# Gated quantised cross-attention product and top-two mixture-of-experts feed-forward with capacity

A Trainium2 kernel in raw Bass, and a series of changes to it. Each change is traced through the code, then its result is given.

The kernel first forms the attention product of each batch, adds it to `x_all`, normalises the rows and routes each row to two of eight experts with at most 640 rows each. SP moves weights and rows and transposes gathered slots, Pool gathers and scatters rows by index, PE multiplies, and ACT and DVE split values into fp16 high and low halves and combine the results. Each expert runs 16 first-layer tiles through two PSUM banks of `mm1[0]`, then the second layer, then adds its gated rows into `acc`, which Pool scatters back to the output. SBUF and PSUM regions are reused between the routing phase and the experts. Counting semaphores, many of them one increment per tile, order the five engines and the DMA transfers.

## The inputs

The reference program's inputs, by name, type and shape:

~~~text
x: float32 [4, 512, 512]
ctx_2048: float32 [4, 512, 512]
g_xattn: float32 [1]
g_ffn: float32 [1]
L0_ffn_Wg: float32 [512, 8]
L0_ffn_w1: float32 [8, 512, 2048]
L0_ffn_w2: float32 [8, 2048, 512]
~~~

## The kernel

This version passes the check below. Parts that the changes do not touch are left out, as marked.

~~~python
from contextlib import ExitStack
import concourse.bass as bass
from concourse import mybir
F32 = mybir.dt.float32
F16 = mybir.dt.float16
BF16 = mybir.dt.bfloat16
I32 = mybir.dt.int32
ALU = mybir.AluOpType
ACT = mybir.ActivationFunctionType
X = mybir.AxisListType.X
P = 128
B, T, D = 4, 512, 512
E, F = 8, 2048
S = B * T
C = 640
MT = T // P
NT = S // P
KD = D // P
NF = F // P
NS = C // P
WIDE = 512
FULL = WIDE // P
REST = C - WIDE
PART = 32
PARTS = REST // PART
ORDER = [0, 1, FULL, 2, 3]
EPS = 1e-5
FP8_MAX = 448.0
ACT_EPS, W_EPS = 1e-4, 1e-6
EXPONENT = 0x7F800000
HALF_BIAS = 0x1FC00000
SNAP = 2.0 ** 20 * (1.0 + 2.0 ** -6)
SNAP_MIN = 1.5 * 2.0 ** 14 * (1.0 + 2.0 ** -6)
JC = KD * MT
GROUPS = ((0, 8), (8, 12), (12, 16))
W1_TILES = (4, 8, 11, 13)
PEAK_LAG = 8
FIRST_NOTES = 8
NORMS = ((0, 4), (4, 8), (8, 12), (12, 15), (15, 16))
FIRST_KEPT = 6
W_TOP = 32.0
NORM_TOP = 1024.0
W_LEAST = 2.0 ** -100
NORM_LEAST = 2.0 ** -60
GATE_SCALE = 2.0 ** 14
SKIP = 4096.0
FREE_NOTES = 4
COPIES = 16
def need(eng, sem, value):
    if not isinstance(value, int) or value > 0:
        eng.wait_ge(sem, value)
def alone(eng, sem):
    eng.sem_inc(sem, 1)
class Chain:
    def __init__(self, eng, sem, base, steps):
        self.eng, self.sem, self.base, self.steps, self.n = eng, sem, base, steps, 0
    def step(self, ins):
        ins.then_inc(self.sem, 1)
        self.n += 1
        self.eng.wait_ge(self.sem, self.base + self.n)
    def end(self):
        assert self.n == self.steps, (self.n, self.steps)
def build(nc, x, ctx_in, g_xattn, g_ffn, wg, w1, w2, out, xsplit, lists):
    with ExitStack() as stack:
        def sb(name, shape, dt):
            return stack.enter_context(nc.sbuf_tensor(name, shape, dt))
        def ps(name, shape, dt):
            return stack.enter_context(nc.psum_tensor(name, shape, dt))
        def sem(name):
            return stack.enter_context(nc.semaphore(name))
# ... lines 71 to 83 left out
        KB = 256
        region = sb("region", [P, 102 * KB], F32)
        def cut(start_kib, kib, dt=F32):
            piece = region[:, start_kib * KB:(start_kib + kib) * KB]
            return piece if dt == F32 else piece.bitcast(dt)
# ... lines 89 to 113 left out
        def room(start_kib, kib, dt=F32):
            piece = rooms[:, start_kib * KB:(start_kib + kib) * KB]
            return piece if dt == F32 else piece.bitcast(dt)
# ... lines 117 to 154 left out
        goals = sb("goals", [P, 2, NT], I32)
        code_of = sb("code_of", [P, 2, NT], F32)
        unused = sb("unused", [P, 2, NT], F32)
        zeros = sb("zeros", [P, 2 * E * C // P], F32)
        here_gates = sb("here_gates", [P, 2, NT, E], F32)
        entries = sb("entries", [P, NS, 2], F32)
        slot_now = sb("slot_now", [P, NT], F32)
        found = sb("found", [P, NS, 3], F32)
        empty = sb("empty", [P, NS], F32)
        row_next = sb("row_next", [P, NS], I32)
        back_next = sb("back_next", [P, NS], I32)
        back_now = sb("back_now", [P, NS], I32)
        unscale_now = sb("unscale_now", [P, 2], F32)
        gate_now = sb("gate_now", [P, NS], F32)
        gate_rest = sb("gate_rest", [P, 2], F32)
        is_small = sb("is_small", [P, E], F32)
        top1 = sb("top1", [P, NF], F32)
        top2 = sb("top2", [P, KD], F32)
        peak = sb("peak", [P, 2], F32)
        spare = sb("spare", [P, 2], F32)
        peak_all = sb("peak_all", [P, 2], F32)
        unit = sb("unit", [P, 2], F32)
        w_scale = sb("w_scale", [P, 2], F32)
        w_unscale = sb("w_unscale", [P, 2], F32)
        above = cut(40, 4).rearrange("p (i e f) -> p i e f", i=NT, e=E)
        equal = cut(44, 4).rearrange("p (i e f) -> p i e f", i=NT, e=E)
        mm1 = [ps(f"mm1_{i}", [P, 2, 512], F32) for i in range(2)]
        mm2 = [ps(f"mm2_{i}", [P, D], F32) for i in range(2)]
        marks_ps = ps("marks_ps", [P, 512], F32)
        xT_ps = ps("xT_ps", [P, 2 * KD, P], F16)
        def products(f):
            return mm1[0][:, f % 2, :]
# ... lines 187 to 200 left out
        def group_of(i):
            return [i0 <= i < i1 for i0, i1 in GROUPS].index(True)
        def norm_of(i):
            return [i0 <= i < i1 for i0, i1 in NORMS].index(True)
        def logits_of(g):
            return late_logit_ps if g == 2 else logit_ps
        def xqT_of(b):
            return xqT[b % 2].rearrange("p (m k t) -> p m k t", m=MT, k=KD)
# ... lines 209 to 247 left out
        FIND_STEPS, SCALE_STEPS, NOW_STEPS = 1, 3, 5
        WF = NF // KD
        block = stack.enter_context(nc.Block())
        @block.sync
        def _(sp):
            for b in range(B):
                sp.dma_start(x_all[:, b * MT:(b + 1) * MT, :], x_t[:, b * MT:(b + 1) * MT, :]).then_inc(x_in[b], 16)
                sp.dma_start(ctx[b].rearrange("p (k n) -> p k n", k=KD), ctx_t[b]).then_inc(ctx_in_sem[b], 16)
            def first_w1():
                for k in range(KD):
                    sp.dma_start(w1_stage[:, k, :], w1_t[0, :, k, :]).then_inc(w1_in[k], 16)
            def first_w2():
                for k in range(KD):
                    sp.dma_start(w2_stage[:, WF * k:WF * (k + 1), :],
                                 w2_t[0, :, WF * k:WF * (k + 1), :]).then_inc(w2_in[k], 16)
            def store_split(b, h):
                sp.wait_ge(split_ready[b], h + 1)
                half = slice(h * MT // 2, (h + 1) * MT // 2)
                sp.dma_start(xsplit_t[b][:, half, :], xn_split[:, half, :, :].rearrange("p m h d -> p m (h d)")).then_inc(
                    q["split_out"], 16)
            def store_rows(b):
                sp.wait_ge(q["prod_read"], (b + 1) * MT)
                sp.dma_start(out_t[b], x_all[:, b * MT:(b + 1) * MT, :]).then_inc(q["rows_out"], 16)
            first_w1()
            sp.wait_ge(q["prod_done"], 2 * MT)
            first_w2()
            for b in range(B):
                store_split(b, 0)
                store_split(b, 1)
                store_rows(b)
            def turn_slots(n):
                sp.wait_ge(q["mm1_done"], n * NF)
                alone(sp, q["sp_passed"])
                for s in range(NS):
                    if s == FULL:
                        sp.wait_ge(q["rest_first"], n)
                        alone(sp, q["sp_passed"])
                        sp.wait_ge(q["rest_more"], n * (PARTS - 1))
                        alone(sp, q["sp_passed"])
                    sp.wait_ge(x_got[s], 16 * n + 16)
                    alone(sp, q["sp_passed"])
                    sp.dma_start_transpose(xT[:, :, s * P:(s + 1) * P], x_slots[:, s, :]).then_inc(xT_in[s], 16)
            def load_w1_part(e, k, after):
                sp.wait_ge(q["w1_lo"], after * KD + k + 1)
                if W1_TILES[k] > 0:
                    alone(sp, q["sp_passed"])
                    sp.wait_ge(q["mm1_done"], after * NF + W1_TILES[k])
                sp.dma_start(w1_stage[:, k, :], w1_t[e, :, k, :]).then_inc(w1_in[k], 16)
            def load_w2_part(e, k, after):
                sp.wait_ge(q["w2_lo"], after * NF + WF * (k + 1))
                sp.dma_start(w2_stage[:, WF * k:WF * (k + 1), :],
                             w2_t[e, :, WF * k:WF * (k + 1), :]).then_inc(w2_in[k], 16)
            sp.wait_ge(x_got[FULL], 16)
            sp.dma_start_transpose(xT[:, :, FULL * P:NS * P], x_slots[:, FULL, :]).then_inc(xT_in[FULL], 16)
            with nc.sync.Fori(0, E - 1) as e:
                for k in range(KD):
                    load_w1_part(e + 1, k, e)
                    load_w2_part(e + 1, k, e)
                turn_slots(e + 1)
        @block.gpsimd
        def _(pool):
            for t, v in ((eps4, 4.0 * EPS), (eps_row, 4.0 * D * D * EPS), (unit448, 1.0 / FP8_MAX), (ident32, 0.0), (ones32, 1.0), (ident16, 0.0),
                         (before, 0.0), (ones16, 1.0), (lower_e, 0.0), (spare, 0.0), (zeros, 0.0)):
                last = nc.gpsimd.memset(t[:], v)
            last.then_inc(q["const_base"], 1)
            pool.wait_ge(q["const_base"], 1)
            for t in (ident32, ident16):
                last = nc.gpsimd.affine_select(out=t[:, :], in_=t[:, :], compare_op=ALU.not_equal, fill=1.0, base=0,
                                               pattern=[[-1, P]], channel_multiplier=1)
                if t is ident32:
                    last.then_inc(q["ident_ready"], 1)
            nc.gpsimd.affine_select(out=before[:, :], in_=before[:, :], compare_op=ALU.is_ge, fill=1.0, base=0,
# ... lines 320 to 322 left out
            nc.gpsimd.iota(slot_iota[:, :], [[1, C]], base=1, channel_multiplier=0,
                           allow_small_or_imprecise_dtypes=True)
            nc.gpsimd.iota(first_code[:, :], [[C, E]], base=0, channel_multiplier=0,
                           allow_small_or_imprecise_dtypes=True)
            nc.gpsimd.iota(notes[:, :, :, 0], [[0, 2], [P, NT]], base=1, channel_multiplier=1,
                           allow_small_or_imprecise_dtypes=True)
            nc.gpsimd.iota(marks[:, :, 0], [[P, NT]], base=1, channel_multiplier=1,
                           allow_small_or_imprecise_dtypes=True).then_inc(q["consts"], 1)
            pool.dma_start(wg_sb[:, :, :], wg_t).then_inc(q["consts_in"], 16)
            pool.dma_start(lists_flat, zeros[:, :]).then_inc(q["zeros_in"], 16)
            def by_blocks(b, scales):
                parts = ctx[b].rearrange("p (j n) -> p j n", n=P)
                return nc.gpsimd.tensor_tensor(parts, parts, scales.unsqueeze(2).broadcast_to([P, JC, P]), ALU.mult)
            def context_up(b):
                pool.wait_ge(q["c_up_ready"], b + 1)
                by_blocks(b, c_up[:, b, :]).then_inc(c_upped[b], 1)
            def context_down(b):
                pool.wait_ge(q["c_rounded"], b + 1)
                by_blocks(b, c_deq[:, b, :]).then_inc(c_ready[b], 1)
# ... lines 342 to 373 left out
            def gather_x(n, first=False):
                pool.wait_ge(q["idx_ready"], n + 1)
                if not first:
                    for s in range(NS):
                        pool.wait_ge(xT_in[s], 16 * n)
                alone(pool, q["pool_passed"])
                for s in range(NS):
                    pool.indirect_dma_start(
                        x_slots[:, s, :], None, xsplit,
                        bass.IndirectOffsetOnAxis(ap=row_next[:, s:s + 1], axis=0)).then_inc(x_got[s], 16)
            def gather_acc():
                for s in range(NS):
                    pool.indirect_dma_start(
                        acc[:, s, :], None, out_rows,
                        bass.IndirectOffsetOnAxis(ap=row_next[:, s:s + 1], axis=0)).then_inc(acc_got[s], 16)
            def scatter(e, s):
                pool.wait_ge(q["combined"], e * NS + ORDER.index(s) + 2)
                alone(pool, q["pool_passed"])
                pool.indirect_dma_start(
                    out_rows, bass.IndirectOffsetOnAxis(ap=back_now[:, s:s + 1], axis=0), acc[:, s, :], None,
                    bounds_check=S - 1, oob_is_err=False).then_inc(rows_back[s], 16)
            def note_after(j):
                return (j - FREE_NOTES) * 5 // 9
            nc.gpsimd.partition_all_reduce(spare[:, 0:1], spare[:, 1:2], P, bass.bass_isa.ReduceOp.max)
            pool.wait_ge(q["split_out"], 32 * B)
            gather_x(0, first=True)
            pool.wait_ge(q["zeros_in"], 16)
            pool.wait_ge(q["notes_ready"], 1)
            pool.wait_ge(q["rows_out"], 16 * B)
            for i in range(NT):
                if i == FIRST_NOTES:
                    gather_acc()
                for w in range(2):
                    need(pool, q["mm1_done"], min(NF, note_after(2 * i + w)))
                    pool.indirect_dma_start(
                        lists, bass.IndirectOffsetOnAxis(ap=goals[:, w, i:i + 1], axis=0), notes[:, w, i, :], None,
                        bounds_check=E * C - 1, oob_is_err=False).then_inc(q["lists_out"], 16)
            pool.wait_ge(q["lists_out"], 16 * 2 * NT)
            pool.dma_start(entries[:, :, :], lists_t[0]).then_inc(q["entries_in"], 16)
            with nc.gpsimd.Fori(0, E - 1) as e:
                weight_peak(0, e + 1)
                pool.wait_ge(q["now_ready"], e * NOW_STEPS + 1)
                pool.dma_start(entries[:, :, :], lists_t[e + 1]).then_inc(q["entries_in"], 16)
                gather_x(e + 1)
# ... lines 418 to 430 left out
        def _(pe):
# ... lines 432 to 437 left out
            def spread_tops(b):
                pe.wait_ge(q["ctop_diag"], b + 1)
                pe.matmul(spread_ps, ones32[0:JC, :], c_most_diag, start=True, stop=True).then_inc(q["ctop_all"], 1)
            def turn_x(b, ms=range(MT)):
                for m in ms:
# ... lines 443 to 445 left out
                    for k in range(KD):
                        mm = pe.transpose(turn_xs[m % 2][:, k, :], xq[b % 2][:, (m * KD + k) * P:(m * KD + k + 1) * P],
                                          ident32[:, :])
                    mm.then_inc(q["xT_turned"], 1)
            def attend(b, ms=range(MT)):
                for m in ms:
                    i = b * MT + m
                    pe.wait_ge(q["xqT_ready"], i + 1)
                    pe.wait_ge(c_ready[b], 1)
                    need(pe, q["prod_read"], i - len(prod) + 1)
                    for k in range(KD):
                        mm = pe.matmul(prod[i % len(prod)], xqT_of(b)[:, m, k, :], ctx[b][:, k * T:(k + 1) * T],
                                       start=(k == 0), stop=(k == KD - 1))
                    mm.then_inc(q["prod_done"], 1)
            def turn_norm(b, ms=range(MT)):
                for m in ms:
                    i = b * MT + m
                    pe.wait_ge(q["xn_ready"], i + 1)
                    need(pe, q["xnT_ready"], i - 1)
                    for k in range(KD):
                        mm = pe.transpose(turn_ns[m % 2][:, k, :], xn[:, m, k * P:(k + 1) * P], ident32[:, :])
                    mm.then_inc(q["xnT_turned"], 1)
            def router(b, ms=range(MT)):
                for m in ms:
                    i = b * MT + m
                    g = group_of(i)
                    if g == 2:
                        pe.wait_ge(q["xqT_ready"], NT)
                    else:
                        pe.wait_ge(q["c_kept"], B)
                        need(pe, q["logits_read"], min(g, 2))
                    pe.wait_ge(q["xnT_ready"], i + 1)
                    if i == 0:
                        pe.wait_ge(q["consts_in"], 16)
                    bank = mm1[0][:, 1, :] if g >= 2 else spare_ps
                    for k in range(KD):
                        mm = pe.matmul(bank[:, i * E:(i + COPIES) * E], xnT[:, m, k, :],
                                       wg_sb[:, k, :].unsqueeze(1).broadcast_to([P, COPIES, E]),
                                       start=(k == 0), stop=(k == KD - 1), skip_group_check=True)
                    mm.then_inc(q["logits_done"], 1)
            def gram(j, k):
                pe.wait_ge((w1_in, w2_in)[j][k], 16)
                need(pe, q["sums_read"], j)
                data = (w1_stage[:, k, :], w2_stage[:, WF * k:WF * (k + 1), :].rearrange("p f d -> p (f d)"))[j]
                tops = data.bitcast(BF16).rearrange("p (c t) -> p c t", t=2)[:, :, 1]
                for c in range(NF):
                    piece = tops[:, c * P:(c + 1) * P]
                    mm = pe.matmul(gram_ps, piece, piece, start=(k == 0 and c == 0), stop=(k == KD - 1 and c == NF - 1),
                                   skip_group_check=True)
                mm.then_inc(q["grammed"], 1)
            def sums(j):
                pe.wait_ge(q["squared"], j + 1)
                pe.matmul(sums_ps, ones32[:, :], squares[:, j:j + 1], start=True, stop=True,
                          skip_group_check=True).then_inc(q["summed"], 1)
            def place(g):
                pe.wait_ge(q["chosen_ready"], g + 1)
                if g == 0:
                    pe.wait_ge(q["xqT_ready"], NT)
                else:
                    pe.wait_ge(q["place_read"], g)
                for j in range(*GROUPS[g]):
                    pe.matmul(place_ps[:, j, :], before[:, :], chosen16[:, j, :], start=(j == 0), stop=False,
                              skip_group_check=True)
                    mm = pe.matmul(place_ps[:, j + 1:NT + 1, :], ones16[:, :],
                                   chosen16[:, j:j + 1, :].broadcast_to([P, NT - j, E]), start=False,
                                   stop=(j == NT - 1), skip_group_check=True)
                mm.then_inc(q["placed"], 1)
            def find_rows(i0, i1):
                for i in range(i0, i1):
# ... lines 515 to 517 left out
                    for s in range(NS):
                        mm = pe.matmul(found_ps[:, s, 0:1], first_onehot(i)[:, s * P:(s + 1) * P], marks[:, i, 0:1],
                                       start=(i == 0 and s == 0), stop=(i == NT - 1), skip_group_check=True)
                    mm.then_inc(q["found_done"], 1)
            def turn_slots(s, into):
                pe.wait_ge(x_got[s], 16)
                if s >= 2:
                    pe.wait_ge(xT_in[s - 2], 16)
                for j in range(2 * KD):
                    mm = pe.transpose(into[:, j, :], x_slots[:, s, j * P:(j + 1) * P], ident16[:, :])
                mm.then_inc(q["turned_slots"], 1)
            turn_tops(0)
            spread_tops(0)
# ... lines 531 to 565 left out
            turn_norm(1, [0])
            router(0, [0, 1, 2])
            turn_norm(1, [1])
            turn_x(3, [1])
            router(0, [3])
            attend(3, [0])
            turn_norm(1, [2])
            router(1, [0])
            turn_norm(1, [3])
            router(1, [1, 2, 3])
            turn_x(3, [2])
            attend(3, [1, 2])
            turn_norm(2, [0])
            turn_x(3, [3])
            turn_norm(2, [1, 2])
            attend(3, [3])
            turn_norm(2, [3])
            router(2, [0, 1])
            place(0)
            sums(1)
            router(2, [2])
            turn_norm(3, [0])
            router(2, [3])
            turn_norm(3, [1])
            router(3, [0])
            turn_norm(3, [2])
            router(3, [1])
            place(1)
            turn_norm(3, [3])
            router(3, [2, 3])
            find_rows(0, 7)
            place(2)
            find_rows(7, 16)
# ... lines 599 to 602 left out
            PASSES = ((0, 0), (0, 1), (1, 0))
# ... lines 604 to 614 left out
            def first_rows():
                wide = F // PARTS
                for k in range(KD):
                    for wh, xh in PASSES:
                        for g in range(PARTS):
                            mm = pe.matmul(rest1_flat[PART * g:PART * (g + 1), :], xT[:, xh * KD + k, WIDE:WIDE + PART],
                                           w1_split[:, wh, k, wide * g:wide * (g + 1)],
                                           start=(k == 0 and wh + xh == 0), stop=(k == KD - 1 and wh == 1))
                return mm
# ... lines 624 to 628 left out
            def second(e, s, last, first=0, end=NF, extra=None):
                if first == 0:
                    pe.wait_ge(q["combined"], e * NS + (1 if s < 2 else ORDER.index(s - 2) + 2))
                for f in range(first, end):
                    if s == 0:
# ... lines 634 to 638 left out
                if end == NF:
                    mm.then_inc(q["mm2_done"], 1)
            def bump(name):
                pe.matmul(rest2[:, 0:E], ident16[:, :], ones16[:, 0:E], start=True, stop=True).then_inc(q[name], 1)
            def end_loop(name):
                pe.matmul(rest_idle, ident16[:, :], ones16[:, 0:E], start=True, stop=True).then_inc(q[name], 1)
            def no_rest(e, last):
                pe.wait_ge(q["rest2_read"], e + 1)
# ... lines 647 to 658 left out
            def small_rest(e, last):
# ... lines 660 to 664 left out
                for j in range(NF // PARTS):
                    for hh, wh in PASSES:
                        for g in range(PARTS):
                            f = g * (NF // PARTS) + j
                            mm = pe.matmul(rest2[PART * g:PART * (g + 1), :], hidden_rest[:, hh, f, 0, :],
                                           w2_split[:, wh, f, :], start=(j == 0 and hh + wh == 0),
                                           stop=(j == NF // PARTS - 1 and hh == 1))
                mm.then_inc(q["rest2_done"], 1)
            def large_rest(e, last):
                with nc.tensor.Fori(1, PARTS) as c:
# ... lines 675 to 685 left out
            def expert(e, last):
                for s in range(FULL):
                    pe.wait_ge(xT_in[s], 16 * e + 16)
                for f in range(NF):
                    pe.wait_ge(q["hidden_done"], e * NF + f + 1)
                    for k in range(KD):
                        for wh, xh in PASSES:
                            if f == 0 and wh + xh == 0:
                                pe.wait_ge(q["w1_hi"], e * KD + k + 1)
                            if f == 0 and wh == 1:
                                pe.wait_ge(q["w1_lo"], e * KD + k + 1)
                            mm = pe.matmul(products(f), w1_split[:, wh, k, f * P:(f + 1) * P], xT[:, xh * KD + k, 0:WIDE],
                                           start=(k == 0 and wh + xh == 0), stop=(k == KD - 1 and wh == 1))
                    mm.then_inc(q["mm1_done"], 1)
                    if f == 1:
                        load = pe.value_load(loads[0:1, bass.ds(e, 1)], min_val=0, max_val=S)
                second(e, 0, last)
                pe.wait_ge(xT_in[FULL], 16 * e + 16)
                with pe.If(load <= WIDE):
                    no_rest(e, last)
                with pe.Else():
                    some_rest(e, last)
                    with pe.If(load <= WIDE + PART):
                        small_rest(e, last)
                    with pe.Else():
                        large_rest(e, last)
                second(e, 2, last)
                second(e, 3, last)
# ... lines 714 to 718 left out
        def _(act):
            def x_tile(b, m):
                return x_all[:, b * MT + m, :]
# ... lines 722 to 745 left out
            def up(b, h):
                act.wait_ge(q["x_up_ready"], b + 1)
                by_parts(b, range(2 * h, 2 * h + 2), x_up).then_inc(x_upped[b], 1)
# ... lines 749 to 758 left out
            def context_up(b):
                act.wait_ge(q["c_up_ready"], b + 1)
                context_by_blocks(b, c_up).then_inc(c_upped[b], 1)
# ... lines 762 to 800 left out
            def copy_norm(b, ms):
                for m in ms:
                    need(act, q["logits_done"], (b - 1) * MT + m + 1)
                    act.wait_ge(q["xnT_turned"], b * MT + m + 1)
                    nc.scalar.activation(xnT[:, m, :, :], turn_ns[m % 2], ACT.Copy).then_inc(q["xnT_ready"], 1)
            def halve(b, h):
                need(act, q["split_out"], 32 * b)
# ... lines 808 to 810 left out
            def keep_logits(g):
                tiles = slice(*GROUPS[g])
                act.wait_ge(q["logits_done"], GROUPS[g][1])
                nc.scalar.activation(logits[:, tiles, :], logits_of(g)[:, tiles, :], ACT.Copy).then_inc(q["logits_read"], 1)
            def exponents():
                act.wait_ge(q["exp_in"], 1)
                nc.scalar.activation(prob[:, :, :], prob[:, :, :], ACT.Exp).then_inc(q["exp_out"], 1)
            def first_columns(s):
                act.wait_ge(q["turned_slots"], s + 1)
                nc.scalar.activation(xT[:, :, s * P:(s + 1) * P], xT_banks[s % 2][:, :, :],
                                     ACT.Copy).then_inc(xT_in[s], 16)
            act.dma_start(gains[:, 0:1], g_xattn.unsqueeze(0).broadcast_to([P, 1])).then_inc(q["gains_in"], 16)
            act.dma_start(gains[:, 1:2], g_ffn.unsqueeze(0).broadcast_to([P, 1])).then_inc(q["gains_in"], 16)
            gain()
            first_root(0)
# ... lines 826 to 929 left out
            keep_logits(2)
            exponents()
            first_columns(0)
            first_columns(1)
            first_columns(2)
            first_columns(3)
            def expert(e, last):
                for f in range(NF):
                    act.wait_ge(q["mm1_done"], e * NF + f + 1)
                    nc.scalar.activation(hidden[:, 0, f, 0:WIDE], products(f), ACT.Relu).then_inc(q["hidden_hi"], 1)
                    if f == 0:
                        act.wait_ge(q["scale2_ready"], e + 1)
                        act.wait_ge(q["rows_out"], 16 * B)
                    nc.scalar.activation(w2_split[:, 0, f, :], w2_stage[:, f, :], ACT.Copy,
                                         scale=w_scale[:, 1:2]).then_inc(q["w2_hi"], 1)
                for c in range(PARTS):
                    if c == 0:
                        act.wait_ge(q["rest_first"], e + 1)
                    else:
                        act.wait_ge(q["rest_more"], e * (PARTS - 1) + c)
                    act.wait_ge(q["rest_lo"], e * PARTS + c + 1)
                    nc.scalar.activation(rest_piece(0, c), rest1, ACT.Relu).then_inc(q["rest_hi"], 1)
                    if c == 0:
                        act.wait_ge(q["rest_turned"], e + 1)
                        act.wait_ge(q["rest_lo"], e * PARTS + 2)
                        for hh in range(2):
                            ins = nc.scalar.activation(
                                hidden_rest[:, hh, :, 0, :].rearrange("p (g j) c -> p g j c", g=PARTS),
                                rest_turns[:, hh, :, :].rearrange("p j (g c) -> p g j c", g=PARTS), ACT.Copy)
                        ins.then_inc(q["rest_kept"], 1)
                if not last:
                    for s in range(KD):
                        split_w1(e + 1, s)
# ... lines 963 to 966 left out
        def _(dve):
            V = nc.vector
# ... lines 969 to 972 left out
            def x_tile(b, m):
                return x_all[:, b * MT + m, :]
            def over(ap, n):
                return ap.unsqueeze(len(ap.shape)).broadcast_to(list(ap.shape) + [n])
            def blocks(ap):
                return ap.rearrange("p (j d) -> p j d", d=P)
# ... lines 979 to 1011 left out
            def context_top(b):
                dve.wait_ge(ctx_in_sem[b], 16)
                need(dve, q["ctop_turned"], b)
                V.tensor_reduce(c_top, blocks(ctx[b]), X, ALU.max, apply_absolute_value=True).then_inc(q["ctop"], 1)
            def context_most(b):
                dve.wait_ge(q["ctop_turned"], b + 1)
# ... lines 1018 to 1038 left out
            def snap_to(data, mag):
                prep.step(V.scalar_tensor_tensor(data, mag, SNAP_MIN, data, ALU.max, ALU.add))
            def snap_back(data, mag):
                return V.scalar_tensor_tensor(data, mag, SNAP_MIN, data, ALU.max, ALU.subtract)
# ... lines 1043 to 1083 left out
            def first_scale(j):
# ... lines 1085 to 1095 left out
                dve.wait_ge(q[f"scale{j + 1}_ready"], 1)
            def w_peak(n, j):
                parts = (top1, top2)[j]
                V.tensor_reduce(peak[:, j:j + 1], parts[:, :], X, ALU.max).then_inc(q[f"peak{j + 1}_in"], 1)
            def w_scales(n, j, steps):
                ch = Chain(dve, q["scaling"], steps, SCALE_STEPS)
                dve.wait_ge(q[f"peak{j + 1}_out"], n)
                u = unit[:, j:j + 1]
                ch.step(V.tensor_scalar(u, peak_all[:, j:j + 1], W_LEAST, None, ALU.max))
                ch.step(V.tensor_scalar(u.bitcast(I32), u.bitcast(I32), EXPONENT, None, ALU.bitwise_and))
                V.tensor_scalar(w_unscale[:, j:j + 1], u, 1.0 / W_TOP, None, ALU.mult)
                ch.step(V.reciprocal(w_scale[:, j:j + 1], u))
                V.tensor_scalar(w_scale[:, j:j + 1], w_scale[:, j:j + 1], W_TOP, None,
                                ALU.mult).then_inc(q[f"scale{j + 1}_ready"], 1)
                ch.end()
            def peak_w1(n, i):
                if i % (NF // KD) == 0:
                    dve.wait_ge(w1_in[i // (NF // KD)], 16 * n + 16)
                part = w1_stage[:, i // (NF // KD), :].rearrange("p (j f) -> p j f", j=NF // KD)[:, i % (NF // KD), :]
                return V.tensor_reduce(top1[:, i:i + 1], part, X, ALU.max, apply_absolute_value=True)
            def peak_w2(n, k):
                dve.wait_ge(w2_in[k], 16 * n + 16)
                return V.tensor_reduce(top2[:, k:k + 1], w2_stage[:, WF * k:WF * (k + 1), :].rearrange(
                    "p f d -> p (f d)"), X, ALU.max, apply_absolute_value=True)
# ... lines 1120 to 1144 left out
            def first_places(g):
                tiles = slice(*GROUPS[g])
                dve.wait_ge(q["placed"], g + 1)
                prep.step(V.scalar_tensor_tensor(slot_now[:, tiles], place_ps[:, tiles, 0], float(C), chosen[:, tiles, 0],
                                                 ALU.is_lt, ALU.mult))
                V.scalar_tensor_tensor(slot_now[:, tiles], place_ps[:, tiles, 0], 1.0, slot_now[:, tiles], ALU.add,
                                       ALU.mult).then_inc(q["place_read"], 1)
                dve.wait_ge(q["place_read"], g + 1)
            def first_onehots(i0, i1):
                for i in range(i0, i1):
                    if i == 0:
                        dve.wait_ge(q["consts"], 1)
                        dve.wait_ge(q["xT_turned"], NT)
                    elif i == FIRST_KEPT:
                        dve.wait_ge(q["prod_done"], NT)
                    V.tensor_scalar(first_onehot(i), slot_iota[:, :], slot_now[:, i:i + 1], None,
                                    ALU.is_equal).then_inc(q["onehot_ready"], 1)
            def first_rows():
                dve.wait_ge(q["found_done"], NT)
                V.tensor_scalar(row_next[:, :], found_ps[:, :, 0], -1.0, 0.0, ALU.add, ALU.max).then_inc(q["idx_ready"], 1)
                prep.step(V.tensor_scalar(empty[:, :], found_ps[:, :, 0], 0.0, SKIP, ALU.is_equal, ALU.mult))
                V.scalar_tensor_tensor(back_next[:, :], found_ps[:, :, 0], -1.0, empty[:, :], ALU.add,
                                       ALU.add).then_inc(q["rows_found"], 1)
            def places():
                dve.wait_ge(q["place_read"], len(GROUPS))
                prep.step(V.scalar_tensor_tensor(chosen[:, :, :], place_ps[:, 0:NT, :], float(C), chosen[:, :, :],
                                                 ALU.is_lt, ALU.mult))
                prep.step(V.scalar_tensor_tensor(codes[:, :, :], place_ps[:, 0:NT, :], 1.0,
                                                 first_code[:, :].unsqueeze(1).broadcast_to([P, NT, E]), ALU.add, ALU.add))
                prep.step(V.tensor_tensor(codes[:, :, :], codes[:, :, :], chosen[:, :, :], ALU.mult))
# ... lines 1175 to 1177 left out
            def gates():
                dve.wait_ge(q["exp_out"], 1)
                prep.step(V.tensor_reduce(row_a[:, :], prob[:, :, :], X, ALU.add))
                prep.step(V.reciprocal(row_a[:, :], row_a[:, :]))
                prep.step(V.tensor_tensor(prob[:, :, :], prob[:, :, :], over(row_a[:, :], E), ALU.mult))
                prep.step(V.scalar_tensor_tensor(prob[:, :, :], prob[:, :, :], GATE_SCALE, chosen[:, :, :], ALU.mult,
                                                 ALU.mult))
            def notes_of_rows():
                prep.step(V.tensor_reduce(code_of[:, 0, :], codes[:, :, :], X, ALU.max))
                prep.step(V.tensor_reduce(code_of[:, 1, :], codes[:, :, :], X, ALU.add))
                prep.step(V.tensor_tensor(code_of[:, 1, :], code_of[:, 1, :], code_of[:, 0, :], ALU.subtract))
                for w in range(2):
                    here = here_gates[:, w, :, :]
                    prep.step(V.tensor_tensor(here, codes[:, :, :], over(code_of[:, w, :], E), ALU.is_equal))
                    prep.step(V.tensor_tensor(here, here, prob[:, :, :], ALU.mult))
                    V.tensor_reduce(notes[:, w, :, 1], here, X, ALU.add)
                prep.step(V.tensor_scalar(unused[:, :, :], code_of[:, :, :], 0.0, 2 * SKIP, ALU.is_equal, ALU.mult))
                V.scalar_tensor_tensor(goals[:, :, :], code_of[:, :, :], -1.0, unused[:, :, :], ALU.add,
                                       ALU.add).then_inc(q["notes_ready"], 1)
            def list_loads():
                V.tensor_scalar(is_small[:, :], place_ps[:, NT, :], float(WIDE + PART), None, ALU.is_le)
                V.tensor_copy(loads[:, :], place_ps[:, NT, :]).then_inc(q["loads_ready"], 1)
# ... lines 1200 to 1287 left out
            first_onehots(2, 6)
            choose(1)
            low_rows(3, 0)
            first_onehots(6, 7)
            first_places(1)
            first_onehots(7, 12)
            low_rows(3, 1)
            choose(2)
            powers()
            first_places(2)
            first_onehots(12, 16)
            first_rows()
            places()
            list_loads()
            gates()
            notes_of_rows()
            def expert(e, last):
                n = e + 1
                for f in range(NF):
                    dve.wait_ge(q["hidden_hi"], e * NF + f + 1)
                    V.scalar_tensor_tensor(hidden[:, 1, f, 0:WIDE], products(f), 0.0, hidden[:, 0, f, 0:WIDE],
                                           ALU.max, ALU.subtract).then_inc(q["hidden_done"], 1)
                    dve.wait_ge(q["w2_hi"], e * NF + f + 1)
                    V.scalar_tensor_tensor(w2_split[:, 1, f, :], w2_stage[:, f, :], w_scale[:, 1:2],
                                           w2_split[:, 0, f, :], ALU.mult, ALU.subtract).then_inc(q["w2_lo"], 1)
                    if not last and f >= PEAK_LAG:
                        peak_w1(n, f - PEAK_LAG)
                if not last:
                    for i in range(NF - PEAK_LAG, NF):
                        ins = peak_w1(n, i)
                    ins.then_inc(q["peaked"], 1)
                    dve.wait_ge(q["peaked"], e * 2 + 1)
                    w_peak(n, 0)
                def combine(s):
                    dve.wait_ge(q["mm2_done"], e * FULL + s + 1)
                    V.scalar_tensor_tensor(acc[:, s, :], mm2[s % 2][:, :], gate_now[:, s:s + 1], acc[:, s, :],
                                           ALU.mult, ALU.add).then_inc(q["combined"], 1)
                def low_rest(c):
                    dve.wait_ge(q["rest_hi"], e * PARTS + c + 1)
                    V.scalar_tensor_tensor(rest_piece(1, c), rest1, 0.0, rest_piece(0, c),
                                           ALU.max, ALU.subtract).then_inc(q["rest_lo"], 1)
                def combine_rest():
                    dve.wait_ge(q["rest2_done"], e + 1)
                    ch = Chain(dve, q["rest_sum"], e * PARTS, PARTS)
                    ch.step(V.scalar_tensor_tensor(acc[:, FULL, :], rest2, gate_rest[:, 1:2], acc[:, FULL, :],
                                                   ALU.mult, ALU.add))
                    for g in range(PARTS):
                        ins = V.scalar_tensor_tensor(acc[0:PART, FULL, :], rest2[PART * g:PART * (g + 1), :],
                                                     gate_rest[0:PART, 0:1], acc[0:PART, FULL, :], ALU.mult, ALU.add)
                        if g < PARTS - 1:
                            ch.step(ins)
                        else:
                            ins.then_inc(q["combined"], 1)
                    ch.end()
                    dve.wait_ge(q["combined"], e * NS + ORDER.index(FULL) + 2)
                    alone(dve, q["rest2_read"])
                for s in range(NS):
                    dve.wait_ge(acc_got[s], 16 * e + 16)
                V.tensor_copy(unscale_now[:, :], w_unscale[:, :])
                if not last:
                    w_scales(n, 0, e * 2 * SCALE_STEPS)
                    peak_w2(n, 0)
                    peak_w2(n, 1)
                dve.wait_ge(q["entries_in"], 16 * e + 16)
                ch = Chain(dve, q["now_ready"], e * NOW_STEPS, NOW_STEPS)
                V.tensor_copy(back_now[:, :], back_next[:, :])
                ch.step(V.tensor_scalar(gate_now[:, :], entries[:, :, 1], tanhs[:, 1:2], None, ALU.mult))
                ch.step(V.tensor_scalar(gate_now[:, :], gate_now[:, :], 1.0 / GATE_SCALE, None, ALU.mult))
                ch.step(V.tensor_scalar(gate_now[:, :], gate_now[:, :], unscale_now[:, 0:1], unscale_now[:, 1:2],
                                        ALU.mult, ALU.mult))
                ch.step(V.tensor_tensor(gate_rest[:, 0:1], gate_now[:, FULL:NS], is_small[:, bass.ds(e, 1)], ALU.mult))
                ch.step(V.tensor_tensor(gate_rest[:, 1:2], gate_now[:, FULL:NS], gate_rest[:, 0:1], ALU.subtract))
                ch.end()
                combine(0)
                low_rest(0)
                if not last:
                    read_list(n)
                for c in range(1, PARTS):
                    low_rest(c)
                if not last:
                    peak_w2(n, 2)
                    peak_w2(n, 3).then_inc(q["peaked"], 1)
                    dve.wait_ge(q["peaked"], e * 2 + 2)
                    w_peak(n, 1)
                combine(1)
                combine_rest()
# ... lines 1374 to 1385 left out
_INS = ["x", "ctx_2048", "g_xattn", "g_ffn", "L0_ffn_Wg", "L0_ffn_w1", "L0_ffn_w2"]
def kernel(**inputs):
# ... lines 1388 to 1392 left out
    for name in _INS:
        a = np.ascontiguousarray(np.swapaxes(inputs[name], 1, 2) if name == "ctx_2048" else inputs[name])
        arrays["in_" + name] = a
        args.append(nc.dram_tensor("in_" + name, a.shape, mybir.dt.from_np(a.dtype), kind="ExternalInput").ap())
    args.append(nc.dram_tensor("out_0", (B, T, D), F32, kind="ExternalOutput").ap())
    args.append(nc.dram_tensor("x_split", (S, 2 * D), F16, kind="Internal").ap())
    args.append(nc.dram_tensor("lists", (E * C, 2), F32, kind="Internal").ap())
# ... lines 1400 to 1402 left out
~~~

## The check

Each version is built for the chip and then run in the instruction-level simulator with its race detector on. The run must end, and the outputs must be finite and agree with the reference within bounds. A version can fail by a data race (a PSUM bank conflict among them), a semaphore race, a deadlock, NaN or inf, wrong values, a read of memory that it has not written, or a refusal by the build. The simulator fills memory that was never written with NaN and refuses most reads of bytes that still belong to an earlier tile.

## Change 1, to the kernel above

~~~diff
--- before.py
+++ after.py
@@ -295,15 +295,26 @@
                 sp.dma_start(w1_stage[:, k, :], w1_t[e, :, k, :]).then_inc(w1_in[k], 16)
             def load_w2_part(e, k, after):
                 sp.wait_ge(q["w2_lo"], after * NF + WF * (k + 1))
+                alone(sp, q["sp_passed"])
                 sp.dma_start(w2_stage[:, WF * k:WF * (k + 1), :],
                              w2_t[e, :, WF * k:WF * (k + 1), :]).then_inc(w2_in[k], 16)
+            sp.wait_ge(x_got[FULL - 1], 16)
+            alone(sp, q["sp_passed"])
+            load_w1_part(1, 0, 0)
             sp.wait_ge(x_got[FULL], 16)
             sp.dma_start_transpose(xT[:, :, FULL * P:NS * P], x_slots[:, FULL, :]).then_inc(xT_in[FULL], 16)
-            with nc.sync.Fori(0, E - 1) as e:
-                for k in range(KD):
-                    load_w1_part(e + 1, k, e)
+            def weights(e):
+                load_w1_part(e + 1, 1, e)
+                load_w1_part(e + 1, 2, e)
+                load_w2_part(e + 1, 0, e)
+                load_w1_part(e + 1, 3, e)
+                for k in range(1, KD):
                     load_w2_part(e + 1, k, e)
                 turn_slots(e + 1)
+            with nc.sync.Fori(0, E - 2) as e:
+                weights(e)
+                load_w1_part(e + 2, 0, e + 1)
+            weights(E - 2)
         @block.gpsimd
         def _(pool):
             for t, v in ((eps4, 4.0 * EPS), (eps_row, 4.0 * D * D * EPS), (unit448, 1.0 / FP8_MAX), (ident32, 0.0), (ones32, 1.0), (ident16, 0.0),
~~~

The change issues part 0 of the next expert's `w1_stage` load one iteration earlier, reorders the other weight loads in `weights`, and peels the last loop iteration. Two things are to be checked: whether every read of part 0 of `w1_stage` is finished before its earlier load, and whether each wait on SP can be met without a transfer that SP issues later.

`load_w1_part(n + 1, 0, n)` still waits for `w1_lo` at `n * KD + 1` and `mm1_done` at `n * NF + 4`. PE's first tile of expert n waits for `w1_hi` and `w1_lo` of all four parts, so both splits of part 0 are over. DVE's `peak_w1` reads precede `combine(0)` of expert n - 1, and PE's `second(n - 1, 2)` waits for that `combined` count. PE's `gram` reads of expert 0's part stand ahead of its tiles on PE, so every read is finished. The prologue loads expert 1 and trips 0 to 5 load experts 2 to 7, each once.

The prologue waits need the gathers and four tiles of expert 0. Those tiles take `xT_in[0]` to `xT_in[3]` from ACT's `first_columns`, and PE asks for `xT_in[FULL]` only after 16 tiles and `second(0, 0)`. DVE first waits for part 0 at `f` = 8 and for part 1 at `f` = 12. By then `mm1_done` has 13 of the expert's tiles and `w2_lo` more than 4, which releases parts 1, 2, `w2` part 0 and part 3 in turn. The later `w2_lo` waits need only DVE's 16 trips. In the loop, part 0 follows the transposes of `turn_slots(e + 1)` that its four tiles need, so no wait closes a circle.

Verdict: it passes the check.

Result: the version passed the check.

## Change 2, on top of change 1

This one passes the check and is taken as given; later changes start from it.

~~~diff
--- before.py
+++ after.py
@@ -33,9 +33,7 @@
 SNAP_MIN = 1.5 * 2.0 ** 14 * (1.0 + 2.0 ** -6)
 JC = KD * MT
 GROUPS = ((0, 8), (8, 12), (12, 16))
-W1_TILES = (4, 8, 11, 13)
-PEAK_LAG = 8
-FIRST_NOTES = 8
+W1_TILES = (0, 1, 3, 7)
 NORMS = ((0, 4), (4, 8), (8, 12), (12, 15), (15, 16))
 FIRST_KEPT = 6
 W_TOP = 32.0
@@ -292,6 +290,7 @@
                 if W1_TILES[k] > 0:
                     alone(sp, q["sp_passed"])
                     sp.wait_ge(q["mm1_done"], after * NF + W1_TILES[k])
+                alone(sp, q["sp_passed"])
                 sp.dma_start(w1_stage[:, k, :], w1_t[e, :, k, :]).then_inc(w1_in[k], 16)
             def load_w2_part(e, k, after):
                 sp.wait_ge(q["w2_lo"], after * NF + WF * (k + 1))
@@ -404,16 +403,15 @@
                     out_rows, bass.IndirectOffsetOnAxis(ap=back_now[:, s:s + 1], axis=0), acc[:, s, :], None,
                     bounds_check=S - 1, oob_is_err=False).then_inc(rows_back[s], 16)
             def note_after(j):
-                return (j - FREE_NOTES) * 5 // 9
+                return (j - FREE_NOTES) * 4 // 7 + 1
             nc.gpsimd.partition_all_reduce(spare[:, 0:1], spare[:, 1:2], P, bass.bass_isa.ReduceOp.max)
             pool.wait_ge(q["split_out"], 32 * B)
             gather_x(0, first=True)
             pool.wait_ge(q["zeros_in"], 16)
             pool.wait_ge(q["notes_ready"], 1)
             pool.wait_ge(q["rows_out"], 16 * B)
+            gather_acc()
             for i in range(NT):
-                if i == FIRST_NOTES:
-                    gather_acc()
                 for w in range(2):
                     need(pool, q["mm1_done"], min(NF, note_after(2 * i + w)))
                     pool.indirect_dma_start(
@@ -591,10 +589,9 @@
             turn_norm(2, [1, 2])
             attend(3, [3])
             turn_norm(2, [3])
-            router(2, [0, 1])
             place(0)
             sums(1)
-            router(2, [2])
+            router(2, [0, 1, 2])
             turn_norm(3, [0])
             router(2, [3])
             turn_norm(3, [1])
@@ -950,7 +947,6 @@
                     nc.scalar.activation(hidden[:, 0, f, 0:WIDE], products(f), ACT.Relu).then_inc(q["hidden_hi"], 1)
                     if f == 0:
                         act.wait_ge(q["scale2_ready"], e + 1)
-                        act.wait_ge(q["rows_out"], 16 * B)
                     nc.scalar.activation(w2_split[:, 0, f, :], w2_stage[:, f, :], ACT.Copy,
                                          scale=w_scale[:, 1:2]).then_inc(q["w2_hi"], 1)
                 for c in range(PARTS):
@@ -1321,14 +1317,12 @@
                     dve.wait_ge(q["w2_hi"], e * NF + f + 1)
                     V.scalar_tensor_tensor(w2_split[:, 1, f, :], w2_stage[:, f, :], w_scale[:, 1:2],
                                            w2_split[:, 0, f, :], ALU.mult, ALU.subtract).then_inc(q["w2_lo"], 1)
-                    if not last and f >= PEAK_LAG:
-                        peak_w1(n, f - PEAK_LAG)
-                if not last:
-                    for i in range(NF - PEAK_LAG, NF):
-                        ins = peak_w1(n, i)
-                    ins.then_inc(q["peaked"], 1)
-                    dve.wait_ge(q["peaked"], e * 2 + 1)
-                    w_peak(n, 0)
+                    if not last:
+                        ins = peak_w1(n, f)
+                        if f == NF - 1:
+                            ins.then_inc(q["peaked"], 1)
+                            dve.wait_ge(q["peaked"], e * 2 + 1)
+                            w_peak(n, 0)
                 def combine(s):
                     dve.wait_ge(q["mm2_done"], e * FULL + s + 1)
                     V.scalar_tensor_tensor(acc[:, s, :], mm2[s % 2][:, :], gate_now[:, s:s + 1], acc[:, s, :],
~~~

## Change 3, on top of change 2

~~~diff
--- before.py
+++ after.py
@@ -589,9 +589,10 @@
             turn_norm(2, [1, 2])
             attend(3, [3])
             turn_norm(2, [3])
+            router(2, [0, 1])
             place(0)
             sums(1)
-            router(2, [0, 1, 2])
+            router(2, [2])
             turn_norm(3, [0])
             router(2, [3])
             turn_norm(3, [1])
@@ -947,6 +948,7 @@
                     nc.scalar.activation(hidden[:, 0, f, 0:WIDE], products(f), ACT.Relu).then_inc(q["hidden_hi"], 1)
                     if f == 0:
                         act.wait_ge(q["scale2_ready"], e + 1)
+                        act.wait_ge(q["rows_out"], 16 * B)
                     nc.scalar.activation(w2_split[:, 0, f, :], w2_stage[:, f, :], ACT.Copy,
                                          scale=w_scale[:, 1:2]).then_inc(q["w2_hi"], 1)
                 for c in range(PARTS):
~~~

The change puts `router(2, [0, 1])` back ahead of `place(0)` and restores ACT's wait on `rows_out` before its first `w2_split` write. Two things are to be checked: whether `rows_out` can reach `16 * B` without work that ACT does after that wait, and whether the sums of `router(2, [0, 1])` remain intact in their PSUM bank until `keep_logits` reads them.

`rows_out` gains 16 from each of four `store_rows` calls, the last of which waits for `prod_read` at 16. ACT's wait stands in expert 0 behind `first_columns(3)`, which needs the gathers and so `split_out` at 128; SP has then passed all eight `store_split` calls. `prod_read` counts reads of attention products, and the last of these, `attend(3, [3])`, precedes `router(3, [2, 3])` on PE. ACT's earlier `keep_logits(2)` has already waited for `logits_done` at 16, hence for `xn_ready` at 16, the normalised rows after the attention. `rows_out` reaches 64 without any later ACT step.

Tiles 8 and 9 belong to group 1. They wait for `logits_read` at 1 and write columns from 64 and from 72 of `spare_ps`. Each closes its four matmuls at `k` = 3 before `place(0)`. The starts that follow clear written-bits and no data, and `place(0)` and `sums(1)` write `place_ps` and `sums_ps`. Tiles 10 and 11 begin at columns 80 and 88, beyond columns 64 to 79. Tile 12 goes to `mm1[0][:, 1, :]`. `keep_logits(1)` reads columns 64 to 95 after `logits_done` reaches 12, so the sums are intact.

Verdict: it passes the check.

Result: the version passed the check.

## Change 4, on top of change 2

~~~diff
--- before.py
+++ after.py
@@ -589,9 +589,10 @@
             turn_norm(2, [1, 2])
             attend(3, [3])
             turn_norm(2, [3])
+            router(2, [0, 1])
             place(0)
             sums(1)
-            router(2, [0, 1, 2])
+            router(2, [2])
             turn_norm(3, [0])
             router(2, [3])
             turn_norm(3, [1])
@@ -1358,7 +1359,7 @@
                 V.tensor_copy(back_now[:, :], back_next[:, :])
                 ch.step(V.tensor_scalar(gate_now[:, :], entries[:, :, 1], tanhs[:, 1:2], None, ALU.mult))
                 ch.step(V.tensor_scalar(gate_now[:, :], gate_now[:, :], 1.0 / GATE_SCALE, None, ALU.mult))
-                ch.step(V.tensor_scalar(gate_now[:, :], gate_now[:, :], unscale_now[:, 0:1], unscale_now[:, 1:2],
+                ch.step(V.tensor_scalar(gate_now[:, :], gate_now[:, :], w_unscale[:, 0:1], w_unscale[:, 1:2],
                                         ALU.mult, ALU.mult))
                 ch.step(V.tensor_tensor(gate_rest[:, 0:1], gate_now[:, FULL:NS], is_small[:, bass.ds(e, 1)], ALU.mult))
                 ch.step(V.tensor_tensor(gate_rest[:, 1:2], gate_now[:, FULL:NS], gate_rest[:, 0:1], ALU.subtract))
~~~

The change puts `router(2, [0, 1])` back ahead of `place(0)` and scales `gate_now` by `w_unscale` instead of `unscale_now`. Two things are to be checked: whether the sums of `router(2, [0, 1])` remain intact in their PSUM bank until `keep_logits` reads them, and whether `w_unscale` holds expert `e`'s factors when `gate_now` is multiplied by them.

`router(2, [0, 1])` handles tiles 8 and 9 of group 1, after `logits_read` has reached 1. Each tile is four matmuls into `spare_ps`, 128 columns wide, beginning at columns 64 and 72. Both chains are closed before `place(0)` and `sums(1)`, which write `place_ps` and `sums_ps`. Tiles 10 and 11 begin at columns 80 and 88, their starts clear bits and no data, and tile 12 uses `mm1[0][:, 1, :]`. `keep_logits(1)` waits for `logits_done` at 12 and finds columns 64 to 79 intact.

The hidden products of expert `e` were made with expert `e`'s weight scale, so `gate_now` must carry the matching factor. DVE copies that pair to `unscale_now`, then runs `w_scales(n, 0, e * 2 * SCALE_STEPS)` with `n = e + 1`, which overwrites `w_unscale[:, 0:1]` from the next expert's peak. Only then does `gate_now` read it. Column 1 is still expert `e`'s, but column 0 is not for experts 0 to 6. `EXPONENT` reduces each peak to a power of two, so wherever the factors of neighbouring experts differ, the expert's whole contribution is off by a factor of two or more. The outputs are wrong.

Verdict: it gives wrong values.

Result: the version gave wrong values.

~~~text
output 0 (4, 512, 512): relative error 2.294e-02 (under 2e-2 is asked for); farthest at (3, 147, 199): 0.6628904938697815 for 1.0136373043060303
~~~
